# A change to a kernel

A Trainium2 kernel in raw Bass. Each change is traced through the code before it is run; then its result is given, and at the end why.

## The inputs

From the reference program:

~~~python
kernel_name = 'mk_audio_tower_d1_tok_audfeat256_8b3ab7'
~~~

The reference program's inputs, by name, type and shape:

~~~text
x: float32 [8, 3000, 256]
L0_tok_blur_kernel: float32 [3, 1, 256]
L0_attn_Wk: float32 [256, 256]
L0_attn_Wq: float32 [256, 256]
L0_attn_Wv: float32 [256, 256]
L0_attn_Wlr: float32 [256, 1]
L0_attn_blr: float32 [1]
L0_attn_Ws: float32 [2, 256, 256]
L0_attn_bs: float32 [2, 256]
L0_ffn_Wr: float32 [256, 8]
L0_ffn_br: float32 [8]
L0_ffn_W1: float32 [8, 256, 256]
L0_ffn_b1: float32 [8, 256]
L0_ffn_g1: float32 [8, 256]
L0_ffn_be1: float32 [8, 256]
L0_ffn_m1: float32 [8, 256]
L0_ffn_v1: float32 [8, 256]
L0_ffn_W2: float32 [8, 256, 256]
L0_ffn_b2: float32 [8, 256]
L0_ffn_g2: float32 [8, 256]
L0_ffn_be2: float32 [8, 256]
L0_ffn_m2: float32 [8, 256]
L0_ffn_v2: float32 [8, 256]
L0_ffn_Wo: float32 [8, 256, 256]
L0_ffn_bo: float32 [8, 256]
~~~

## The kernel

This version passes the check below. Parts that the changes do not touch are left out, as marked.

~~~python
from contextlib import ExitStack
import concourse.bass as bass
from concourse import mybir
F32 = mybir.dt.float32
F32R = mybir.dt.float32r
ALU = mybir.AluOpType
ACT = mybir.ActivationFunctionType
AX_X = mybir.AxisListType.X
B = 8
D = 256
KT = D // 128
TOK = 125
NJ = 12
TILES = B * NJ
TOKENS = NJ * TOK
CH = 4
CHUNKS = NJ // CH
E = 8
GRP = 4
NTOK = GRP * TOK
TP = TOK + 1
HI, LO = 0, 1
LR, WD, ADAM_EPS, MAX_ALR = 0.001, 0.01, 1e-8, 0.1
LN_EPS, BN_EPS = 1e-5, 1e-3
GRAD_SCALE = MAX_ALR * 2.0 / D
POOL, STATS, RSTD, NORM, X_T, LAYER0, LAYER1, BACK1, GRAD0 = -1, 1, 2, 3, 4, 5, 6, 7, 8
class Step:
    def __init__(self, b, t):
        self.b, self.t = b, t
    def has(self, lag):
        return not isinstance(self.b, int) or 0 <= NJ * self.b + self.t - lag < TILES
    def n(self, lag):
        return self.b * NJ + (self.t - lag + 1)
    def slot(self, lag, ring):
        return (self.t - lag) % ring
    def chunk(self, lag):
        return (self.t - lag) // CH
    def part(self, lag):
        return (self.t - lag) % CH
class Pace:
    def __init__(self, J, n):
        self.J, self.i = J, n
    def has(self, lag=0):
        return not isinstance(self.J, int) or 0 <= 16 * (self.J - 1) + self.i - lag < 16 * NJ
    def n(self, lag=0, per=1):
        return self.J * (16 * per) + per * (self.i - lag + 1 - 16)
    def expert(self, lag=0):
        return (self.i - lag) % E
    def group(self, lag=0):
        return (self.i - lag) // E % 2
    def tile(self, lag):
        b = self.i - lag
        return b if 0 <= b < B and not (isinstance(self.J, int) and self.J >= NJ) else None
    def m(self, b, per=1):
        return self.J * (B * per) + (b + 1) * per
    def has_m(self, b):
        return not isinstance(self.J, int) or self.J * B + b >= 0
def audio_tower(nc, x, blur, wk, wq, wv, wlr, blr, ws, bs, wr, br, w1, b1, g1, be1, m1, v1,
                w2, b2, g2, be2, m2, v2, wo, bo, out):
    h_dram = nc.dram_tensor("h_dram", (B, TOKENS, D), F32, kind="Internal").ap()
    q_dram = nc.dram_tensor("q_dram", (B, TOKENS, D), F32, kind="Internal").ap()
    with ExitStack() as keep:
        def sb_keep(name, shape, dt=F32):
            return keep.enter_context(nc.sbuf_tensor(name, shape, dt))
# ... lines 65 to 76 left out
        with ExitStack() as ex:
            def sb_ex(name, shape, dt=F32):
                return ex.enter_context(nc.sbuf_tensor(name, shape, dt))
# ... lines 80 to 82 left out
def gradient_sweep(nc, x, blur, wk, wq, wv, wlr, blr, ws, bs, norm1, norm2, h_dram, q_dram,
# ... lines 84 to 87 left out
    with ExitStack() as ctx:
        def sb(name, shape, dt=F32):
            return ctx.enter_context(nc.sbuf_tensor(name, shape, dt))
        def psum(name, shape):
            return ctx.enter_context(nc.psum_tensor(name, shape, F32))
        def sem(name):
            return ctx.enter_context(nc.semaphore(name))
# ... lines 95 to 117 left out
        hbuf = sb("hbuf", [TOK, CHUNKS, CH, D])
        qbuf = sb("qbuf", [TOK, 3, D])
        stats = sb("stats", [TOK, 2, 6])
        mv = sb("mv", [TOK, 2, 2])
# ... lines 122 to 130 left out
        x1 = sb("x1", [TOK, 2, D])
# ... lines 132 to 134 left out
        sg1 = sb("sg1", [TOK, 2, D])
        rate = sb("rate", [TOK, 4, 1])
        s1 = sb("s1", [TOK, 2, D])
# ... lines 138 to 153 left out
        p_v = psum("p_v", [128, 512])
        p_z1 = psum("p_z1", [128, 512])
# ... lines 156 to 170 left out
        tok_ops = sem("tok_ops")
        h_stored = [sem(f"h_stored{c}") for c in range(CHUNKS)]
        q_stored = [sem(f"q_stored{r}") for r in range(3)]
        stats_ready = sem("stats_ready")
        mv_ready = sem("mv_ready")
# ... lines 176 to 185 left out
        rate_ready = sem("rate_ready")
# ... lines 187 to 192 left out
        u_ready = sem("u_ready")
# ... lines 194 to 198 left out
        sg1_ready = sem("sg1_ready")
        s1_ready = sem("s1_ready")
        m1_ready = sem("m1_ready")
        f1_ready = sem("f1_ready")
        diff_ready = sem("diff_ready")
# ... lines 204 to 221 left out
        LOADS = 12
        TOK_OPS = 5
        def pool_slot(r):
            return 0 if r == 0 else 1 + (r - 1) % 8
        def gradient_steps(engine, step):
            for t in range(NJ):
                step(Step(0, t))
            with engine.Fori(1, B - 1) as b:
                for t in range(NJ):
                    step(Step(b, t))
            for t in range(NJ):
                step(Step(B - 1, t))
            for t in range(GRAD0):
                step(Step(B, t))
        with nc.Block() as block:
            @block.sync
            def _(sp):
                def load_rows(b, c):
                    one = slice(b, b + 1) if isinstance(b, int) else bass.ds(b, 1)
                    src = x_rows[one].rearrange("a p n -> p (a n)")
                    first, last = (8 * c + 2 if c else 0), min(8 * c + 10, 2 * NJ)
                    sp.dma_start(rows[:, first:last, :].rearrange("p r d -> p (r d)"),
                                 src[:, first * D:last * D]).then_inc(x_loaded[c], 16)
                    if c == CHUNKS - 1:
                        sp.dma_start(rows[0:TOK - 1, 2 * NJ:, :].rearrange("p r d -> p (r d)"),
                                     src[1:TOK, 0:2 * D]).then_inc(x_loaded[c], 16)
                        for r in (2 * NJ, 2 * NJ + 1):
                            sp.dma_start(rows[TOK - 1:TOK, r, :],
                                         src[TOK - 1:TOK, (2 * NJ - 1) * D:]).then_inc(x_loaded[c], 16)
# ... lines 251 to 269 left out
                def step(s):
                    b, t = s.b, s.t
                    if not isinstance(b, int) or b < B:
                        if not isinstance(b, int) or b < B - 1:
                            if t in (5, 9):
                                sp.wait_ge(pooled, s.n(0))
                                load_rows(b + 1, (t - 5) // CH)
                    if t == 0 and isinstance(b, int) and b == 0:
                        return
                    if t == 0 and (not isinstance(b, int) or b < B):
                        sp.wait_ge(pooled, s.n(1))
                        load_rows(b, CHUNKS - 1)
                    if s.has(STATS) and s.part(STATS) == CH - 1:
                        c = s.chunk(STATS)
                        sp.wait_ge(tok_ops, s.n(STATS) * TOK_OPS)
                        bb = b if c >= 0 else b - 1
                        one = slice(bb, bb + 1) if isinstance(bb, int) else bass.ds(bb, 1)
                        c = c % CHUNKS
                        sp.dma_start(h_tok[one].rearrange("a p n -> p (a n)")[:, c * CH * D:(c + 1) * CH * D],
                                     hbuf[:, c, :, :].rearrange("p u d -> p (u d)")).then_inc(h_stored[c], 16)
                    if s.has(LAYER0):
                        j = t - LAYER0
                        bb = b if j >= 0 else b - 1
                        one = slice(bb, bb + 1) if isinstance(bb, int) else bass.ds(bb, 1)
                        j = j % NJ
                        sp.wait_ge(q_copied, s.n(LAYER0))
                        sp.dma_start(q_tok[one].rearrange("a p n -> p (a n)")[:, j * D:(j + 1) * D],
                                     qbuf[:, j % 3, :]).then_inc(q_stored[j % 3], 16)
# ... lines 298 to 308 left out
            def _(po):
# ... lines 310 to 324 left out
                def tokenize(s):
# ... lines 326 to 331 left out
                    po.tensor_tensor(h, pool[:, pool_slot(2 * s.t), :], blur_w[:, 0, :],
                                     ALU.mult).then_inc(tok_ops, 1)
                    if s.has(1):
                        po.wait_ge(tok_ops, s.n(1) * TOK_OPS)
                    po.tensor_tensor(tap1[:, :], pool[:, pool_slot(2 * s.t + 1), :], blur_w[:, 1, :],
                                     ALU.mult).then_inc(tok_ops, 1)
                    po.tensor_tensor(tap2[:, :], pool[:, pool_slot(2 * s.t + 2), :], last,
                                     ALU.mult).then_inc(tok_ops, 1)
                    po.wait_ge(tok_ops, s.n(0) * TOK_OPS - 3)
                    po.tensor_tensor(h, h, tap1[:, :], ALU.add).then_inc(tok_ops, 1)
                    po.wait_ge(tok_ops, s.n(0) * TOK_OPS - 1)
                    po.tensor_tensor(h, h, tap2[:, :], ALU.add).then_inc(tok_ops, 1)
                def step(s):
                    if s.has(RSTD):
                        k = s.slot(RSTD, 2)
                        po.wait_ge(mv_ready, s.n(RSTD))
                        po.tensor_tensor(var_eps[:, k, :], mv[:, k, 1:2], ln_eps[0:TOK, :],
                                         ALU.add).then_inc(eps_added, 1)
                        po.wait_ge(eps_added, s.n(RSTD))
                        if s.has(RSTD + 2):
                            po.wait_ge(xn_ready, s.n(RSTD + 2))
                        po.tensor_tensor(rstd[:, k, :], var_eps[:, k, :], minus_half[0:TOK, 0:1],
                                         ALU.pow).then_inc(rstd_ready, 1)
                    if s.has(GRAD0):
                        k = s.slot(GRAD0, 2)
                        po.wait_ge(dz0h_ready, s.n(GRAD0))
                        if s.has(GRAD0 + 2):
                            po.wait_ge(g0_added, s.n(GRAD0 + 2))
                        po.tensor_tensor(dz0s[:, k, LO, :], dz0[:, k, :], dz0s[:, k, HI, :],
                                         ALU.subtract).then_inc(dz0l_ready, 1)
                    if s.has(NORM):
                        k, r = s.slot(NORM, 2), s.slot(NORM, 6)
                        po.wait_ge(xh_ready, s.n(NORM))
                        po.tensor_tensor(xs[:, r, LO, :], xn[:, k, :], xs[:, r, HI, :],
                                         ALU.subtract).then_inc(xl_ready, 1)
                    if s.has(0):
                        tokenize(s)
                    if s.has(LAYER0):
                        k = s.slot(LAYER0, 2)
                        po.wait_ge(m0_ready, s.n(LAYER0))
                        if s.has(LAYER0 + 4):
                            po.wait_ge(dz0_ready, s.n(LAYER0 + 4))
                        po.tensor_tensor(f0[:, s.slot(LAYER0, 4), :], sg0[:, k, :], m0[:, k, :],
                                         ALU.subtract).then_inc(f0_ready, 1)
                gradient_steps(po, step)
                count = [0]
                def link(ins):
                    count[0] += 1
                    ins.then_inc(bn_done, 1)
                    po.wait_ge(bn_done, count[0])
# ... lines 382 to 392 left out
            def _(act):
                def step(s):
                    if s.has(LAYER1):
# ... lines 396 to 399 left out
                        nc.scalar.activation(sg1[:, k, :], p_z1[0:TOK, 0:D],
                                             ACT.Sigmoid).then_inc(sg1_ready, 1)
                    if s.has(X_T):
                        act.wait_ge(xt_filled, s.n(X_T))
                        if s.has(X_T + 3):
                            act.wait_ge(q_filled, s.n(X_T + 3))
                        nc.scalar.copy(x_t[:, s.slot(X_T, 3)].rearrange("p h k t -> p (h k t)"),
                                       p_t[:, 0:4 * TP]).then_inc(xt_ready, 1)
# ... lines 408 to 413 left out
                    if s.has(NORM):
                        act.wait_ge(xn_ready, s.n(NORM))
                        if s.has(NORM + 6):
                            act.wait_ge(g0_added, s.n(NORM + 6))
                        nc.scalar.copy(xs[:, s.slot(NORM, 6), HI, :],
                                       xn[:, s.slot(NORM, 2), :]).then_inc(xh_ready, 1)
                    if s.has(LAYER0):
                        act.wait_ge(v_filled, s.n(LAYER0))
                        if s.has(LAYER0 + 4):
                            act.wait_ge(back_ready, s.n(LAYER0 + 4))
                        nc.scalar.activation(rate[:, s.slot(LAYER0, 4), :], p_v[0:TOK, D:D + 1], ACT.Sigmoid,
                                             bias=rate_bias[:, :]).then_inc(rate_ready, 1)
                    if s.has(LAYER1):
                        k = s.slot(LAYER1, 2)
# ... lines 428 to 431 left out
                    if s.has(LAYER0):
                        k, r = s.slot(LAYER0, 2), s.slot(LAYER0, 3)
                        act.wait_ge(x1_ready, s.n(LAYER0))
                        if s.has(LAYER0 + 3):
                            act.wait_ge(g1_added, s.n(LAYER0 + 3))
                        nc.scalar.copy(x1s[:, r, HI, :], x1[:, k, :]).then_inc(x1h_ready, 1)
                    if s.has(LAYER0):
                        act.wait_ge(q_filled, s.n(LAYER0))
                        if s.has(LAYER0 + 3):
                            i3 = (s.t - LAYER0) // 3
                            act.wait_ge(q_stored[s.slot(LAYER0, 3)], s.b * 64 + 16 * i3)
                        nc.scalar.copy(qbuf[:, s.slot(LAYER0, 3), :], p_z1[0:TOK, D:2 * D]).then_inc(q_copied, 1)
                    if s.has(LAYER1):
                        act.wait_ge(dz1t_filled, s.n(LAYER1))
# ... lines 446 to 455 left out
                    if s.has(BACK1):
                        k = s.slot(BACK1, 2)
                        act.wait_ge(dz0_ready, s.n(BACK1))
                        if s.has(BACK1 + 2):
                            act.wait_ge(g0_added, s.n(BACK1 + 2))
                        nc.scalar.copy(dz0s[:, k, HI, :], dz0[:, k, :]).then_inc(dz0h_ready, 1)
                gradient_steps(act, step)
                act.wait_ge(par_filled, 1)
                nc.scalar.copy(par_t[:, :, :].rearrange("p i c -> p (i c)"),
                               p_v[:, 0:10 * KT * E]).then_inc(par_ready, 1)
            @block.vector
            def _(dve):
                count = [0]
                def link(ins, s=chain):
                    count[0] += 1
                    ins.then_inc(s, 1)
                    dve.wait_ge(s, count[0])
                def split(high, low, src):
                    link(nc.vector.tensor_copy(high, src))
                    link(nc.vector.tensor_tensor(low, src, high, ALU.subtract))
                def pool_rows(s):
                    t = s.slot(POOL, NJ)
                    c = t // CH
                    b = s.b if s.t - POOL < NJ else s.b + 1
                    dve.wait_ge(x_loaded[c], (b + 1) * (64 if c == CHUNKS - 1 else 16))
                    if s.has(POOL + 3):
                        dve.wait_ge(tok_ops, s.n(POOL + 3) * TOK_OPS)
                    first, last = (2 * t + 1 if t else 0), 2 * t + 3
                    at = pool_slot(first)
                    nc.vector.tensor_tensor(pool[:, at:at + last - first, :], rows[:, first:last, :],
                                            rows[:, first + 1:last + 1, :], ALU.max).then_inc(pooled, 1)
                pool_rows(Step(0, POOL))
                dve.wait_ge(loaded, 16 * LOADS)
                dve.wait_ge(consts, 2)
                link(nc.vector.tensor_copy(eye_r[:, :], eye[:, 0:TP]))
                for p in (0, 32):
                    link(nc.vector.memset(bias_on[p:p + 1, :].bitcast(F32), 1.0))
                dve.wait_ge(setup_t, 1)
                link(nc.vector.tensor_copy(wk_t[:, :, :].rearrange("p k n -> p (k n)"), p_kz[:, :]))
                dve.sem_inc(wk_t_done, 1)
                split(w_v[:, HI, :, 0:D], w_v[:, LO, :, 0:D], raw_v[:, :, :])
                split(w_v[:, HI, :, D:], w_v[:, LO, :, D:], raw_lr[:, :, :])
                split(w_kz[:, HI, :, 0:D], w_kz[:, LO, :, 0:D], raw_k[:, :, :])
                dve.wait_ge(kw0_filled, 1)
                split(w_kz[:, HI, :, D:], w_kz[:, LO, :, D:], p_z1[:, :].rearrange("p (k n) -> p k n", k=KT))
                split(w_q[:, HI], w_q[:, LO], raw_q[:, :, :])
                split(w_1[:, HI], w_1[:, LO], raw_w[:, 1])
                split(bias_h[:, :, :], bias_l[:, :, :], raw_b[:, :, :])
                link(nc.vector.tensor_copy(bias[0:1], bias_h[0:1]))
                link(nc.vector.tensor_copy(bias[32:33], bias_l[32:33]))
                split(w_1t[:, HI].rearrange("p k n -> p (k n)"), w_1t[:, LO].rearrange("p k n -> p (k n)"),
                      p_dx[:, :])
                dve.sem_inc(setup_v, 1)
                def step(s):
                    if s.has(LAYER1):
                        k = s.slot(LAYER1, 2)
                        dve.wait_ge(sg1_ready, s.n(LAYER1))
                        nc.vector.tensor_tensor(s1[:, k, :], p_z1[0:TOK, 0:D], sg1[:, k, :],
                                                ALU.mult).then_inc(s1_ready, 1)
                    if s.has(NORM):
                        k = s.slot(NORM, 2)
                        h = hbuf[:, s.chunk(NORM) % CHUNKS, s.part(NORM), :]
                        dve.wait_ge(rstd_ready, s.n(NORM))
                        if s.has(NORM + 2):
                            dve.wait_ge(xl_ready, s.n(NORM + 2))
                        nc.vector.tensor_scalar(xn[:, k, :], h, mv[:, k, 0:1], rstd[:, k, :],
                                                ALU.subtract, ALU.mult).then_inc(xn_ready, 1)
                    if s.has(LAYER1):
                        k = s.slot(LAYER1, 2)
                        dve.wait_ge(s1_ready, s.n(LAYER1))
                        nc.vector.scalar_tensor_tensor(out=m1[:, k, :], in0=sg1[:, k, :], scalar=1.0,
                                                       in1=s1[:, k, :], op0=ALU.subtract,
                                                       op1=ALU.mult).then_inc(m1_ready, 1)
                        nc.vector.tensor_tensor(diff[:, k, :], u[:, k, :], s1[:, k, :],
                                                ALU.add).then_inc(diff_ready, 1)
                        dve.wait_ge(m1_ready, s.n(LAYER1))
                        nc.vector.tensor_tensor(f1[:, k, :], sg1[:, k, :], m1[:, k, :],
                                                ALU.subtract).then_inc(f1_ready, 1)
                    if s.has(LAYER1):
                        k = s.slot(LAYER1, 2)
                        dve.wait_ge(f1_ready, s.n(LAYER1))
                        if s.has(LAYER1 + 2):
                            dve.wait_ge(dz1l_ready, s.n(LAYER1 + 2))
                        nc.vector.scalar_tensor_tensor(out=dz1[:, k, :], in0=diff[:, k, :],
                                                       scalar=rate[:, s.slot(LAYER1, 4), :],
                                                       in1=f1[:, k, :], op0=ALU.mult,
                                                       op1=ALU.mult).then_inc(dz1_ready, 1)
                    if s.has(LAYER0):
                        k = s.slot(LAYER0, 2)
                        dve.wait_ge(sg0_ready, s.n(LAYER0))
                        nc.vector.tensor_tensor(s0[:, k, :], p_kz[0:TOK, D:2 * D], sg0[:, k, :],
                                                ALU.mult).then_inc(s0_ready, 1)
                    if s.has(LAYER1):
                        k = s.slot(LAYER1, 2)
                        dve.wait_ge(dz1h_ready, s.n(LAYER1))
                        nc.vector.tensor_tensor(dz1s[:, k, LO, :], dz1[:, k, :], dz1s[:, k, HI, :],
                                                ALU.subtract).then_inc(dz1l_ready, 1)
                    if s.has(LAYER0):
                        k = s.slot(LAYER0, 2)
                        dve.wait_ge(s0_ready, s.n(LAYER0))
                        if s.has(LAYER0 + 2):
                            dve.wait_ge(x1h_ready, s.n(LAYER0 + 2))
                        nc.vector.tensor_tensor(x1[:, k, :], p_kz[0:TOK, 0:D], s0[:, k, :],
                                                ALU.add).then_inc(x1_ready, 1)
                        nc.vector.scalar_tensor_tensor(out=m0[:, k, :], in0=sg0[:, k, :], scalar=1.0,
                                                       in1=s0[:, k, :], op0=ALU.subtract,
                                                       op1=ALU.mult).then_inc(m0_ready, 1)
                    if s.has(STATS):
                        h = hbuf[:, s.chunk(STATS) % CHUNKS, s.part(STATS), :]
                        dve.wait_ge(tok_ops, s.n(STATS) * TOK_OPS)
                        nc.vector.bn_stats(stats[:, s.slot(STATS, 2), :], h).then_inc(stats_ready, 1)
                    if s.has(LAYER0):
                        k = s.slot(LAYER0, 2)
                        dve.wait_ge(x1h_ready, s.n(LAYER0))
                        r = s.slot(LAYER0, 3)
                        nc.vector.tensor_tensor(x1s[:, r, LO, :], x1[:, k, :], x1s[:, r, HI, :],
                                                ALU.subtract).then_inc(x1l_ready, 1)
                    if s.has(STATS):
                        dve.wait_ge(stats_ready, s.n(STATS))
                    if s.has(POOL):
                        pool_rows(s)
                    if s.has(STATS):
                        k = s.slot(STATS, 2)
                        nc.vector.bn_aggr(mv[:, k, :], stats[:, k, :]).then_inc(mv_ready, 1)
                    if s.has(BACK1):
                        k = s.slot(BACK1, 2)
                        dve.wait_ge(dx_filled, s.n(BACK1))
                        nc.vector.scalar_tensor_tensor(out=back[:, k, :], in0=diff[:, k, :],
                                                       scalar=rate[:, s.slot(BACK1, 4), :],
                                                       in1=p_dx[0:TOK, 0:D],
                                                       op0=ALU.mult, op1=ALU.add).then_inc(back_ready, 1)
                    if s.has(LAYER0):
                        k = s.slot(LAYER0, 2)
                        dve.wait_ge(rate_ready, s.n(LAYER0))
                        nc.vector.tensor_tensor(u[:, k, :], x1[:, k, :], p_v[0:TOK, 0:D],
                                                ALU.subtract).then_inc(u_ready, 1)
                    if s.has(BACK1):
                        k = s.slot(BACK1, 2)
                        dve.wait_ge(back_ready, s.n(BACK1))
                        dve.wait_ge(f0_ready, s.n(BACK1))
                        if s.has(BACK1 + 2):
                            dve.wait_ge(dz0l_ready, s.n(BACK1 + 2))
                        nc.vector.tensor_tensor(dz0[:, k, :], back[:, k, :], f0[:, s.slot(BACK1, 4), :],
                                                ALU.mult).then_inc(dz0_ready, 1)
                gradient_steps(dve, step)
                count[0] = 0
                A = adam_v
                dve.wait_ge(g0_added, TILES)
                link(nc.vector.tensor_copy(g0_raw[:, :, :].rearrange("p k n -> p (k n)"), p_g0[:, :]), A)
                def adam(g, p, rows_=128, two=None):
                    mag_, ratio_, new = (t[0:rows_, :] if two is None else
                                         t[0:rows_, :].rearrange("p (l n) -> p l n", l=two)
                                         for t in (mag, ratio, stepped))
                    link(nc.vector.tensor_scalar(ratio_, g, GRAD_SCALE, None, ALU.mult), A)
                    link(nc.vector.scalar_tensor_tensor(out=mag_, in0=ratio_, scalar=-1.0, in1=ratio_,
                                                        op0=ALU.mult, op1=ALU.max), A)
                    link(nc.vector.tensor_scalar(mag_, mag_, ADAM_EPS, None, ALU.add), A)
                    link(nc.vector.reciprocal(mag_, mag_), A)
                    link(nc.vector.scalar_tensor_tensor(out=ratio_, in0=ratio_, scalar=LR, in1=mag_,
                                                        op0=ALU.mult, op1=ALU.mult), A)
                    link(nc.vector.scalar_tensor_tensor(out=new, in0=p, scalar=1.0 - LR * WD, in1=ratio_,
                                                        op0=ALU.mult, op1=ALU.subtract), A)
                    return new
                for l, grad in ((1, p_g1), (0, p_kz)):
                    if l == 0:
                        dve.wait_ge(adam_t, 1)
# ... lines 622 to 632 left out
            def _(pe):
# ... lines 634 to 649 left out
                def product(dst, left, right, start=True, stop=True):
                    n = 0
                    for k in range(KT):
                        for h, g in ((HI, HI), (HI, LO), (LO, HI)):
                            n += 1
                            last = mm(dst, left(h, k), right(g, k), start=start and n == 1,
                                      stop=stop and n == 3 * KT, skip_group_check=True)
                    return last
                def transposes(src):
                    for h in (HI, LO):
                        for k in range(KT):
                            at = (h * KT + k) * TP
                            last = mm(p_t[:, at:at + TP], src[:, h, k * 128:(k + 1) * 128],
                                      eye_r[0:TOK, :], start=True, stop=True, skip_group_check=True)
                    return last
                def gradient(dst, left, right, l, first, first_bias):
                    for m in range(KT):
                        for h, g in ((HI, HI), (HI, LO), (LO, HI)):
                            mm(dst[:, m * D:(m + 1) * D], left[:, h, m * 128:(m + 1) * 128],
                               right[:, g, :], start=first, stop=True, skip_group_check=True)
                            first = False
                    for g in (HI, LO):
                        last = mm(p_gb[:, l * D:(l + 1) * D], ones[:, :], right[:, g, :],
                                  start=first_bias, stop=True, skip_group_check=True)
                        first_bias = False
                    return last
                def step(s):
# ... lines 677 to 685 left out
                    if s.has(X_T):
                        pe.wait_ge(xl_ready, s.n(X_T))
                        if s.has(X_T + 1):
                            pe.wait_ge(xt_ready, s.n(X_T + 1))
                        if s.has(LAYER0 + 1):
                            pe.wait_ge(x1t_ready, s.n(LAYER0 + 1))
                        transposes(xs[:, s.slot(X_T, 6)]).then_inc(xt_filled, 1)
                    if s.has(LAYER0):
                        xt = x_t[:, s.slot(LAYER0, 3)]
# ... lines 695 to 701 left out
                        if s.has(LAYER0 + 1):
                            pe.wait_ge(u_ready, s.n(LAYER0 + 1))
                        product(p_v[0:TOK, 0:D + 2], lambda h, k: xt[:, h, k, 0:TOK],
                                lambda h, k: w_v[:, h, k, :]).then_inc(v_filled, 1)
                        if s.has(LAYER1):
                            pe.wait_ge(s1_ready, s.n(LAYER1))
                        product(p_z1[0:TOK, D:2 * D], lambda h, k: xt[:, h, k, 0:TOK],
                                lambda h, k: w_q[:, h, k, :]).then_inc(q_filled, 1)
                    if s.has(BACK1):
                        dt = dz1_t[:, s.slot(BACK1, 2)]
                        pe.wait_ge(dz1t_ready, s.n(BACK1))
                        if s.has(BACK1 + 1):
                            pe.wait_ge(back_ready, s.n(BACK1 + 1))
                        product(p_dx[0:TOK, 0:D], lambda h, k: dt[:, h, k, 0:TOK],
                                lambda h, k: w_1t[:, h, k, :]).then_inc(dx_filled, 1)
                    if s.has(LAYER1):
                        pe.wait_ge(dz1l_ready, s.n(LAYER1))
                        if s.has(X_T):
                            pe.wait_ge(xt_ready, s.n(X_T))
                        else:
                            pe.wait_ge(x1t_ready, s.n(LAYER1))
# ... lines 723 to 727 left out
                    if s.has(LAYER0):
# ... lines 729 to 731 left out
                        elif s.has(X_T):
                            pe.wait_ge(xt_ready, s.n(X_T))
                        transposes(x1s[:, s.slot(LAYER0, 3)]).then_inc(x1t_filled, 1)
                    if s.has(GRAD0):
                        pe.wait_ge(dz0l_ready, s.n(GRAD0))
                        gradient(p_g0, xs[:, s.slot(GRAD0, 6)], dz0s[:, s.slot(GRAD0, 2)], 0,
                                 known and s.b * NJ + s.t == GRAD0, False).then_inc(g0_added, 1)
                gradient_steps(pe, step)
                pe.wait_ge(par_loaded, 160)
                pe.wait_ge(u_ready, TILES)
                for i in range(10):
                    last = nc.tensor.transpose(p_v[:, i * KT * E:(i + 1) * KT * E], par[:, i, :],
# ... lines 744 to 751 left out
def block_sweep(nc, wr, br, ffn_raw, bo, h_dram, q_dram, out, ffn_w, bn_scale, bn_shift,
# ... lines 753 to 756 left out
    with ExitStack() as ctx:
        def sb(name, shape, dt=F32):
            return ctx.enter_context(nc.sbuf_tensor(name, shape, dt))
        def psum(name, shape):
            return ctx.enter_context(nc.psum_tensor(name, shape, F32))
        def sem(name):
            return ctx.enter_context(nc.semaphore(name))
# ... lines 764 to 784 left out
        stats = sb("stats2", [TOK, 6])
        mv = sb("mv2", [TOK, 2, 2])
# ... lines 787 to 830 left out
        mv_ready = sem("mv2_ready")
# ... lines 832 to 862 left out
        SOFT = 8
        ADDS = B - 1
# ... lines 865 to 867 left out
        RING = len(places)
        def raw(n):
            return places[n % RING].rearrange("p (k n) -> p k n", k=KT)
        def wait_low(engine, n):
            i, e = jobs[n]
            if i < 2:
                engine.wait_ge(w12_low, 2 * e + i + 1)
            else:
                engine.wait_ge(w3_low, e + 1)
        def weight_jobs(s, first):
            n = 3 * (s.i - first)
            return range(n, n + 3) if isinstance(s.J, int) and s.J == 0 and 0 <= n < len(jobs) else ()
        def macros(engine, step):
            for J in (0, 1):
                for n in range(16):
                    step(Pace(J, n))
            with engine.Fori(2, NJ) as J:
                for n in range(16):
                    step(Pace(J, n))
            for n in range(16):
                step(Pace(NJ, n))
            for n in range(2):
                step(Pace(NJ + 1, n))
        def retrieves(s):
            return not isinstance(s.J, int) or s.J < NJ
        def col(J, shift):
            j = J + shift
            return slice(j, j + 1) if isinstance(j, int) else bass.ds(j, 1)
        with nc.Block() as block:
            @block.sync
            def _(sp):
# ... lines 899 to 901 left out
                def load_queries(s, b):
                    if s.has_m(b - 4):
                        sp.wait_ge(q1_ready, s.m(b - 4))
                    sp.dma_start(qin[:, b % 4, :], q_j[b, col(s.J, 0)].rearrange("a p d -> p (a d)")
                                 ).then_inc(q_loaded[b % 4], 16)
                def load_tokens(s, b):
                    if s.has_m(b - 8) and s.has():
                        sp.wait_ge(acc_ready, s.J * B + (b + 1 - B))
                    sp.dma_start(res[:, b, :], h_j[b, col(s.J, 0)].rearrange("a p d -> p (a d)")
                                 ).then_inc(h_loaded[b], 16)
                def hand_over(s, g):
                    sp.wait_ge(xt_ready, s.m(GRP * g + GRP - 1))
                    if s.has():
                        sp.wait_ge(l1_filled, Pace(s.J, 8 * g + 7).n(0, 2))
                    at = slice(GRP * g, GRP * g + GRP)
                    sp.dma_start(xt_use[:, :, :, at, :].rearrange("p h k b t -> p (h k) (b t)").bitcast(F32),
                                 xt_new[:, :, :, at, :].rearrange("p h k b t -> p (h k) (b t)").bitcast(F32)
                                 ).then_inc(copied[g], 16)
                def store(s, g, shift):
                    sp.wait_ge(mixed, s.n(2, 4))
                    sp.dma_start(out_j[col(s.J, shift), :, GRP * g:GRP * g + GRP, :].rearrange("a p b d -> p (a b) d"),
                                 acc[:, GRP * g:GRP * g + GRP, :]).then_inc(out_stored[g], 16)
                def step(s):
                    if retrieves(s) and s.i < B:
                        load_queries(s, s.i)
                    if s.tile(2) is not None:
                        load_tokens(s, s.tile(2))
                    for n in weight_jobs(s, 0):
                        i, e = jobs[n]
                        if n >= RING:
                            wait_low(sp, n - RING)
                        sp.dma_start(raw(n), ffn_raw[i][e].rearrange("(k p) n -> p k n", p=128)
                                     ).then_inc(w_loaded[n % RING], 16)
                    if s.i == 1 and s.has(2):
                        store(s, 1, -2)
                    if s.i == 9 and s.has(2):
                        store(s, 0, -1)
                    if retrieves(s) and s.i == 10:
                        hand_over(s, 0)
                    if retrieves(s) and s.i == 15:
                        hand_over(s, 1)
# ... lines 943 to 946 left out
            def _(po):
                def step(s):
                    if s.has() and s.i in (1, 3):
                        g = s.i // 3
                        po.wait_ge(yb_ready, s.J)
                        if s.has(16):
                            po.wait_ge(out_stored[g], s.J * 16 - 16)
                        for b in range(GRP * g, GRP * g + GRP):
                            po.tensor_tensor(acc[:, b, :], res[:, b, :], yb[:, :], ALU.add).then_inc(acc_ready, 1)
                    b = s.tile(4)
                    if b is not None:
                        po.wait_ge(mv_ready, s.m(b))
                        po.tensor_tensor(var_eps[:, :], mv[:, b % 2, 1:2], ln_eps[0:TOK, :],
                                         ALU.add).then_inc(eps_added, 1)
                        po.wait_ge(eps_added, s.m(b))
                        if s.has_m(b - 2):
                            po.wait_ge(xn_ready, s.m(b - 2))
                        po.tensor_tensor(rstd[:, b % 2, :], var_eps[:, :], minus_half[0:TOK, 0:1],
                                         ALU.pow).then_inc(rstd_ready, 1)
                    b = s.tile(5)
                    if b is not None and b > 0:
                        po.wait_ge(xn_ready, s.m(b))
                        if b > 1:
                            po.wait_ge(feat_added, s.J * ADDS + (b - 1))
                        elif s.has_m(-1):
                            po.wait_ge(featl_ready, s.J)
                        po.tensor_tensor(feat[:, :], xn2[:, 0, :] if b == 1 else feat[:, :], xn2[:, b % 2, :],
                                         ALU.add).then_inc(feat_added, 1)
                    for n in weight_jobs(s, 1):
                        i, e = jobs[n]
                        if i < 2:
                            po.wait_ge(w_high, n + 1)
                            po.tensor_tensor(ffn_w[i][:, e, LO], raw(n), ffn_w[i][:, e, HI],
                                             ALU.subtract).then_inc(w12_low, 1)
                macros(po, step)
            @block.scalar
            def _(act):
# ... lines 984 to 996 left out
                def step(s):
                    b = s.tile(2)
# ... lines 999 to 1003 left out
                    b = s.tile(1)
# ... lines 1005 to 1010 left out
                    b = s.tile(0)
# ... lines 1012 to 1016 left out
                    b = s.tile(6)
# ... lines 1018 to 1036 left out
                    b = s.tile(4)
# ... lines 1038 to 1042 left out
                    b = s.tile(3)
# ... lines 1044 to 1051 left out
                    b = s.tile(2)
# ... lines 1053 to 1066 left out
                    b = s.tile(5)
# ... lines 1068 to 1080 left out
            def _(dve):
                dve.wait_ge(const_loaded, 48)
                nc.vector.tensor_copy(w_r[:, HI], raw_r[:, :, :]).then_inc(const_v, 1)
                dve.wait_ge(const_v, 1)
                nc.vector.tensor_tensor(w_r[:, LO], raw_r[:, :, :], w_r[:, HI], ALU.subtract).then_inc(const_v, 1)
                def mix(s, half):
                    e, g = s.expert(2), s.group(2)
                    dve.wait_ge(l3_filled, s.n(2, 2) - (1 - half))
                    for t in range(2):
                        b = GRP * g + 2 * half + t
                        if e == 0:
                            dve.wait_ge(acc_ready, s.J * B + (b + 1 - B - (B if s.i < 2 else 0)))
                        else:
                            dve.wait_ge(mixed, s.n(3, 4) - (3 - 2 * half - t))
                        nc.vector.scalar_tensor_tensor(out=acc[:, b, :], in0=p_3[half][0:TOK, t, :],
                                                       scalar=gate[:, e:e + 1], in1=acc[:, b, :],
                                                       op0=ALU.mult, op1=ALU.add).then_inc(mixed, 1)
                def low(s, lag, full, parts, high, low_):
                    for m in range(KT):
                        dve.wait_ge(high, s.n(lag, 2) - (KT - 1 - m))
                        nc.vector.tensor_tensor(parts[:, LO, m, :], full[:, m, 0:NTOK], parts[:, HI, m, :],
                                                ALU.subtract).then_inc(low_, 1)
                def soft(k, s, ins):
                    ins.then_inc(soft_v, 1)
                    dve.wait_ge(soft_v, s.J * SOFT + k)
                def step(s):
# ... lines 1107 to 1122 left out
                    b = s.tile(2)
                    if b is not None:
# ... lines 1125 to 1127 left out
                        nc.vector.tensor_tensor(rs[:, :], p_z[0:TOK, 0:D], rsg[:, 0, :],
                                                ALU.mult).then_inc(sa_ready, 1)
                        dve.wait_ge(sa_ready, s.m(b))
                        nc.vector.tensor_tensor(q1[:, b % 3, :], qin[:, b % 4, :], rs[:, :],
# ... lines 1132 to 1134 left out
                    b = s.tile(0)
                    if b is not None:
                        dve.wait_ge(qh_ready, s.m(b))
                        nc.vector.tensor_tensor(qs[:, LO, :], qin[:, b % 4, :], qs[:, HI, :],
                                                ALU.subtract).then_inc(ql_ready, 1)
                    if retrieves(s) and s.i == 15:
                        dve.wait_ge(logits_filled, s.J + 1)
# ... lines 1142 to 1156 left out
                    b = s.tile(4)
                    if b is not None:
                        dve.wait_ge(q1_ready, s.m(min(b + 2, B - 1)))
                        dve.wait_ge(sgb_ready, s.m(b))
                        nc.vector.tensor_tensor(rs[:, :], p_z[0:TOK, 0:D], rsg[:, 1, :],
                                                ALU.mult).then_inc(sb_ready, 1)
                        dve.wait_ge(sb_ready, s.m(b))
                        nc.vector.tensor_tensor(rs[:, :], q1[:, b % 3, :], rs[:, :],
# ... lines 1165 to 1171 left out
                    b = s.tile(2)
# ... lines 1173 to 1176 left out
                    b = s.tile(5)
# ... lines 1178 to 1184 left out
                    b4 = s.tile(4)
# ... lines 1186 to 1207 left out
            def _(pe):
                mm = nc.tensor.matmul
                def product(dst, left, right, start=True, stop=True):
                    n = 0
                    for k in range(KT):
                        for h, g in ((HI, HI), (HI, LO), (LO, HI)):
                            n += 1
                            last = mm(dst, left(h, k), right(g, k), start=start and n == 1,
                                      stop=stop and n == 3 * KT, skip_group_check=True)
                    return last
                def transposes(src):
                    for h in (HI, LO):
                        for k in range(KT):
                            at = (h * KT + k) * TP
                            last = mm(p_t[:, at:at + TP], src[:, h, k * 128:(k + 1) * 128],
                                      eye_r[0:TOK, :], start=True, stop=True, skip_group_check=True)
                    return last
                def weights_split(s, lag, layer):
                    if isinstance(s.J, int) and s.J == 1 and 0 <= s.i - lag < E:
                        wait_low(pe, 3 * (s.i - lag) + layer)
                def layer(s, lag, bank, w, rhs, filled):
                    e = s.expert(lag)
                    weights_split(s, lag, lag)
                    for m in range(KT):
                        cols = slice(m * 128, (m + 1) * 128)
                        product(bank[m][:, 0:NTOK], lambda h, k: w[:, e, h, k, cols], rhs).then_inc(filled, 1)
                def layer3(s, half):
                    e = s.expert(2)
                    weights_split(s, 2, 2)
                    if s.has(3):
                        pe.wait_ge(mixed, s.n(3, 4) - 2 * (1 - half))
                    for t in range(2):
                        at = (2 * half + t) * TOK
                        last = product(p_3[half][0:TOK, t, :], lambda h, k: h2s[:, h, k, at:at + TOK],
                                       lambda h, k: ffn_w[2][:, e, h, k, :])
                    last.then_inc(l3_filled, 1)
                def retrieval_layer(l, src, filled):
                    product(p_z[0:TOK, 0:D], lambda h, k: src[:, h, k, 0:TOK],
                            lambda h, k: new_w[:, l, h, k, :], stop=False)
                    mm(p_z[0:TOK, 0:D], bias_on[:, :], new_bias[:, l, :], start=False, stop=True,
                       skip_group_check=True).then_inc(filled, 1)
                def step(s):
# ... lines 1250 to 1260 left out
                    b = s.tile(2)
# ... lines 1262 to 1271 left out
                    b = s.tile(1)
# ... lines 1273 to 1283 left out
                    b = s.tile(6)
# ... lines 1285 to 1302 left out
                    b = s.tile(4)
# ... lines 1304 to 1310 left out
                    b = s.tile(3)
# ... lines 1312 to 1334 left out
_INS = ['x', 'L0_tok_blur_kernel', 'L0_attn_Wk', 'L0_attn_Wq', 'L0_attn_Wv', 'L0_attn_Wlr', 'L0_attn_blr',
# ... lines 1336 to 1338 left out
_OUTS = [((B, TOKENS, D), 'float32')]
def kernel(**inputs):
# ... lines 1341 to 1346 left out
    for name in _INS:
        a = _np.ascontiguousarray(inputs[name])
        arrays[f"in_{name}_dram"] = a
        args.append(nc.dram_tensor(f"in_{name}_dram", a.shape, _mybir.dt.from_np(a.dtype), kind="ExternalInput").ap())
    for i, (shape, dtype) in enumerate(_OUTS):
        dt = _mybir.dt.from_np(_np.dtype(dtype))
        args.append(nc.dram_tensor(f"out_{i}_dram", shape, dt, kind="ExternalOutput").ap())
# ... lines 1354 to 1358 left out
~~~

## The check

Each version is built for the chip and then run in the instruction-level simulator with its race detector on. The run must end, and the outputs must be finite and agree with the reference within bounds. A version can fail by a data race, a semaphore race, a deadlock, NaN or inf, wrong values, a read of memory that it has not written, or a refusal by the build. The simulator fills memory that was never written with NaN and refuses most reads of bytes that still belong to an earlier tile.

## Change 1, to the kernel above

~~~diff
--- before.py
+++ after.py
@@ -23,7 +23,7 @@
 LR, WD, ADAM_EPS, MAX_ALR = 0.001, 0.01, 1e-8, 0.1
 LN_EPS, BN_EPS = 1e-5, 1e-3
 GRAD_SCALE = MAX_ALR * 2.0 / D
-POOL, STATS, RSTD, NORM, X_T, LAYER0, LAYER1, BACK1, GRAD0 = -1, 1, 2, 3, 4, 5, 6, 7, 8
+POOL, STATS, AGGR, RSTD, NORM, X_T, LAYER0, LAYER1, BACK1, GRAD0 = -1, 1, 2, 2, 3, 4, 5, 6, 7, 8
 class Step:
     def __init__(self, b, t):
         self.b, self.t = b, t
@@ -507,11 +507,10 @@
                       p_dx[:, :])
                 dve.sem_inc(setup_v, 1)
                 def step(s):
-                    if s.has(LAYER1):
-                        k = s.slot(LAYER1, 2)
-                        dve.wait_ge(sg1_ready, s.n(LAYER1))
-                        nc.vector.tensor_tensor(s1[:, k, :], p_z1[0:TOK, 0:D], sg1[:, k, :],
-                                                ALU.mult).then_inc(s1_ready, 1)
+                    if s.has(POOL):
+                        pool_rows(s)
+                    if s.has(AGGR):
+                        dve.wait_ge(stats_ready, s.n(AGGR))
                     if s.has(NORM):
                         k = s.slot(NORM, 2)
                         h = hbuf[:, s.chunk(NORM) % CHUNKS, s.part(NORM), :]
@@ -520,12 +519,26 @@
                             dve.wait_ge(xl_ready, s.n(NORM + 2))
                         nc.vector.tensor_scalar(xn[:, k, :], h, mv[:, k, 0:1], rstd[:, k, :],
                                                 ALU.subtract, ALU.mult).then_inc(xn_ready, 1)
+                    if s.has(AGGR):
+                        k = s.slot(AGGR, 2)
+                        nc.vector.bn_aggr(mv[:, k, :], stats[:, k, :]).then_inc(mv_ready, 1)
+                    if s.has(LAYER1):
+                        k = s.slot(LAYER1, 2)
+                        dve.wait_ge(sg1_ready, s.n(LAYER1))
+                        nc.vector.tensor_tensor(s1[:, k, :], p_z1[0:TOK, 0:D], sg1[:, k, :],
+                                                ALU.mult).then_inc(s1_ready, 1)
+                    if s.has(LAYER1):
+                        k = s.slot(LAYER1, 2)
+                        dve.wait_ge(rate_ready, s.n(LAYER1))
+                        nc.vector.tensor_tensor(u[:, k, :], x1[:, k, :], p_v[0:TOK, 0:D],
+                                                ALU.subtract).then_inc(u_ready, 1)
                     if s.has(LAYER1):
                         k = s.slot(LAYER1, 2)
                         dve.wait_ge(s1_ready, s.n(LAYER1))
                         nc.vector.scalar_tensor_tensor(out=m1[:, k, :], in0=sg1[:, k, :], scalar=1.0,
                                                        in1=s1[:, k, :], op0=ALU.subtract,
                                                        op1=ALU.mult).then_inc(m1_ready, 1)
+                        dve.wait_ge(u_ready, s.n(LAYER1))
                         nc.vector.tensor_tensor(diff[:, k, :], u[:, k, :], s1[:, k, :],
                                                 ALU.add).then_inc(diff_ready, 1)
                         dve.wait_ge(m1_ready, s.n(LAYER1))
@@ -560,23 +573,12 @@
                         nc.vector.scalar_tensor_tensor(out=m0[:, k, :], in0=sg0[:, k, :], scalar=1.0,
                                                        in1=s0[:, k, :], op0=ALU.subtract,
                                                        op1=ALU.mult).then_inc(m0_ready, 1)
-                    if s.has(STATS):
-                        h = hbuf[:, s.chunk(STATS) % CHUNKS, s.part(STATS), :]
-                        dve.wait_ge(tok_ops, s.n(STATS) * TOK_OPS)
-                        nc.vector.bn_stats(stats[:, s.slot(STATS, 2), :], h).then_inc(stats_ready, 1)
                     if s.has(LAYER0):
                         k = s.slot(LAYER0, 2)
                         dve.wait_ge(x1h_ready, s.n(LAYER0))
                         r = s.slot(LAYER0, 3)
                         nc.vector.tensor_tensor(x1s[:, r, LO, :], x1[:, k, :], x1s[:, r, HI, :],
                                                 ALU.subtract).then_inc(x1l_ready, 1)
-                    if s.has(STATS):
-                        dve.wait_ge(stats_ready, s.n(STATS))
-                    if s.has(POOL):
-                        pool_rows(s)
-                    if s.has(STATS):
-                        k = s.slot(STATS, 2)
-                        nc.vector.bn_aggr(mv[:, k, :], stats[:, k, :]).then_inc(mv_ready, 1)
                     if s.has(BACK1):
                         k = s.slot(BACK1, 2)
                         dve.wait_ge(dx_filled, s.n(BACK1))
@@ -584,11 +586,10 @@
                                                        scalar=rate[:, s.slot(BACK1, 4), :],
                                                        in1=p_dx[0:TOK, 0:D],
                                                        op0=ALU.mult, op1=ALU.add).then_inc(back_ready, 1)
-                    if s.has(LAYER0):
-                        k = s.slot(LAYER0, 2)
-                        dve.wait_ge(rate_ready, s.n(LAYER0))
-                        nc.vector.tensor_tensor(u[:, k, :], x1[:, k, :], p_v[0:TOK, 0:D],
-                                                ALU.subtract).then_inc(u_ready, 1)
+                    if s.has(STATS):
+                        h = hbuf[:, s.chunk(STATS) % CHUNKS, s.part(STATS), :]
+                        dve.wait_ge(tok_ops, s.n(STATS) * TOK_OPS)
+                        nc.vector.bn_stats(stats[:, s.slot(STATS, 2), :], h).then_inc(stats_ready, 1)
                     if s.has(BACK1):
                         k = s.slot(BACK1, 2)
                         dve.wait_ge(back_ready, s.n(BACK1))
~~~

### Trace

1. The diff, hunk by hunk.
- Hunk 1: adds `AGGR` = 2; ten names, ten values; RSTD stays 2, the other lags are unchanged.
- Hunk 2: the DVE step now opens with `pool_rows(s)` and `dve.wait_ge(stats_ready, s.n(AGGR))`; the `s1` block leaves the top. Touches `pool`, `rows`, `pooled`, `tok_ops`, `x_loaded`.
- Hunk 3: after the NORM block come `bn_aggr` at lag 2 (`mv`, `stats`, `mv_ready`), the `s1` block (`p_z1`, `sg1`), and `u` at lag 6 (`x1`, `p_v`, `rate_ready`, `u_ready`); a `u_ready` wait precedes `diff`.
- Hunk 4: removes `bn_stats`, the `stats_ready` wait, `pool_rows` and `bn_aggr` at lag 1 from mid-step.
- Hunk 5: removes `u` at lag 5; `bn_stats` at lag 1 takes its place.

2. Numbering. With g = 12b + t, lag L handles tile g − L, and `s.n(L)` = g − L + 1. Steps run g = 0..103; tiles 0..95.

3. `pool_rows` at the top. Step g pools tile g+1 after `dve.wait_ge(tok_ops, s.n(POOL + 3) * TOK_OPS)`, that is (g−1)·5, tokenize of tile g−2, done in GpSimd step g−2. Can that close a cycle? GpSimd step g−2 needs `mv_ready` ≥ g−3 and `xh_ready`, both fed by DVE step g−2. Sync's `load_rows` waits on `pooled` at `s.n(0)` or `s.n(1)`, now raised earlier in the step. At t=11 the `x_loaded[0]` wait needs the load issued at sync step t=5. All are earlier steps, so no cycle. The waits of `tokenize` on `pooled` are left out.

4. `stats` and `bn_aggr`. `bn_stats` for tile g−1 writes slot (t−1)%2 at the end of step g; `bn_aggr` reads tile g−2 from slot t%2 after `stats_ready` ≥ g−1. At g=2: wait for 1, raised by step 1 for tile 0, slot 0. At g=97: tile 95, wait for 96, raised at g=96. The counts agree. Rewrite of slot t%2 comes at the end of step g+1 on the same engine; in between the DVE waits on `rstd_ready` ≥ g−1 (step g+1, NORM), which follows GpSimd's `mv_ready` ≥ g−1 wait. That chain orders the rewrite after the read.

5. `mv` ring of two. Step g: `xn` reads slot (t−3)%2, `bn_aggr` writes slot t%2, a different slot. The previous reader of slot t%2 is `xn` of tile g−4 in step g−1, and GpSimd's `var_eps` add of tile g−4, which precedes `rstd_ready` ≥ g−3, waited in step g−1. For `xn` of tile g−4: ACT copies it after `xn_ready` ≥ g−3 in its step g−1, and ACT's later `x1h_ready` increment of that step is waited by DVE step g−1 before `x1s` LO when LAYER0 is present. For g−1 < 5 that wait is absent: step 4 writes slot 0 for tile 2 while `xn` of tile 0 was issued in step 3 with only queue order and intervening instructions between them. This is a possible early write-after-read on one engine, kept open.

6. GpSimd RSTD timing. `po.wait_ge(mv_ready, s.n(RSTD))` at GpSimd step g needs `bn_aggr` of DVE step g. Before it DVE needs `tok_ops` (g−1)·5, `stats_ready`, `rstd_ready` ≥ g−2 (GpSimd step g−1) and `xl_ready` ≥ g−4 (GpSimd step g−2). None comes from GpSimd step g; the chain is acyclic.

7. `u` at lag 6: operands. `x1[:, k]` with k = (t−6)%2 was written in step g−1, and DVE waited `x1h_ready` ≥ g−5 there, which follows `x1_ready`. `p_v` holds tile g−6 until PE's LAYER0 product of step g, guarded by `pe.wait_ge(u_ready, s.n(LAYER0 + 1))` = g−5, exactly the count after the new `u` of step g. At g=6: `u` of tile 0 raises 1, PE waits for 1. At g=101: tile 95 raises 96 = TILES, which meets `pe.wait_ge(u_ready, TILES)`. ACT's read of `p_v[0:TOK, D:D + 1]` for tile g−6 ends before `rate_ready` ≥ g−5; its next read follows `v_filled` ≥ g−4, after `u_ready`. The bank has one engine at a time. One PSUM input, SBUF output: legal.

8. Does `u` close a cycle with PE? DVE step g reaches `u` after `sg1_ready` ≥ g−5, which needs the `p_z1` layer-1 product. That product is not in the printed PE lines; lines 677 to 685 and the ACT waits at 396 to 399 are left out. The printed `pe.wait_ge(s1_ready, s.n(LAYER1))` stands after the `v_filled` product; the only unprinted places after it are 723 to 731, so the ordering is not shown in full. If the `z1` fill precedes the `u_ready` wait, or lies in the previous step, there is no cycle. A fill after the `s1_ready` wait of the same step is impossible, since `s1` reads it, and no left-out lines lie between the `u_ready` wait and the `s1_ready` wait. So the fill precedes the `u_ready` wait. After PE's wait, DVE's earlier needs (step 6, `rate_ready` from ACT step g−1) do not depend on PE step g's later work. ACT step g issues `sg1` first. No cycle.

9. `diff` reading `u`. The Trainium skill (VectorE: DVE Perf Modes) says the drain does not make a same-engine read-after-write safe; `dve.wait_ge(u_ready, s.n(LAYER1))` supplies the semaphore at g−5. Closed.

10. Rewrites around `u`. `u[:, k]` is rewritten at step g+2; `diff` of step g read it, and `dz1` then reads `diff`, with `dz1h_ready` waited in step g, which is downstream. `x1[:, k]` is rewritten in step g+1 (tile g−4), after DVE's own `u_ready` ≥ g−5 wait, which covers `u`'s read. Previously DVE had no such wait, so this is tighter.

11. The moved `s1` block keeps `sg1_ready`. `rate` for `dz1`: slot (t−6)%4, now covered in the same step by `rate_ready` ≥ g−5. The removed blocks took the waits on `tok_ops`, `stats_ready` and `rate_ready` with them; each reappears at the new place with the matching lag.

12. `hbuf` reads. `bn_stats` of tile g−1 waits `tok_ops` ≥ g·5. `xn` of tile g−3 is covered by the earlier waits. Tokenize rewrites a chunk 12 tiles later; GpSimd step g has waited `mv_ready` ≥ g−1 and `xn_ready` ≥ g−3 by then, far past tile g−12. Tokenize of tile g−1 in GpSimd step g−1 needs nothing from the end of DVE step g.

13. Return to step 5, g=4. DVE step 4 waits `rstd_ready` ≥ 2, raised in GpSimd step 3 for tile 1; `s.has(RSTD + 2)` at g=3 is false, so no `xn_ready` wait precedes it. `xl_ready` wait needs `s.has(5)`, false at g=4. `stats_ready` ≥ 3 is raised by `bn_stats` of tile 2 at the end of DVE step 3, issued after `xn` of tile 0 on the same queue; the Trainium skill (PSUM — Partial Sum Buffer) gives the VectorE queue as strict FIFO and completion-attached increments. `bn_stats` itself follows `tok_ops` ≥ 15. So `dve.wait_ge(stats_ready, s.n(AGGR))` waits on a later DVE instruction than `xn`, which narrows this gap; g=5 and the tail steps have the same cover.

14. Weighing. No count disagrees, no cycle appears, no new operand is illegal. The riskiest new accesses are `bn_aggr` rewriting `mv` slot t%2, closed by `dve.wait_ge(stats_ready, s.n(AGGR))`, and `u` reading `p_v` a step later, closed by `pe.wait_ge(u_ready, s.n(LAYER0 + 1))`. A race report on the early `mv` rewrite remains possible but unlikely. The version is expected to pass.

Verdict before the run: it passes the check (chance of passing: 82 in 100).

### Result

The version passed the check.

## Why change 1 passed

A near version failed with a data race:

~~~text
RaceCondition: Single-core race (core 0)
READ(u) without proper synchronization with prior op WRITE(u) which is DVE instruction #50, but this READ is only synchronized with DVE instructions through #49.
Prior Instruction I-2637 : DVE TensorTensor wait:S[rate_ready]>=1 out=[dt.float32@u_set:[[512, 125], [1, 256]]] in=[dt.float32@x1_set:[[512, 125], [1, 256]], dt.float32@p_v_set:[[512, 125], [1, 256]]] op=AluOpType.subtract  update:S[u_ready]++1
Current Instruction I-2640 : DVE TensorTensor out=[dt.float32@diff_set:[[512, 125], [1, 256]]] in=[dt.float32@u_set:[[512, 125], [1, 256]], dt.float32@s1_set:[[512, 125], [1, 256]]] op=AluOpType.add  update:S[diff_ready]++1
~~~

From that version to this one:

~~~diff
--- before.py
+++ after.py
@@ -539,4 +539,5 @@
                                                        in1=s1[:, k, :], op0=ALU.subtract,
                                                        op1=ALU.mult).then_inc(m1_ready, 1)
+                        dve.wait_ge(u_ready, s.n(LAYER1))
                         nc.vector.tensor_tensor(diff[:, k, :], u[:, k, :], s1[:, k, :],
                                                 ALU.add).then_inc(diff_ready, 1)
~~~

The change moves `u` from lag 5 near the end of the DVE step to lag 6, where only the `m1` instruction stands between the write of `u[:, k, :]` and its read by `diff`. Both run on VectorE, and `dve.wait_ge(s1_ready, s.n(LAYER1))` covers only the `s1` write, issued just before `u`. The line that keeps it right is `dve.wait_ge(u_ready, s.n(LAYER1))`: at g=6 it waits for 1, raised by tile 0's `u`.

The near version lacks that line. Its message names the pair: I-2637 writes `u` as DVE instruction #50, and I-2640 reads it synchronized only through #49. The rule, as the message shows it for this VectorE pair: the read needs a wait or an explicit drain that covers the writer. In the original kernel `u` was written one step earlier, and the `s1_ready` wait, raised by a later DVE instruction, covered it.

The message and the Trainium skill (VectorE: DVE Perf Modes) differ here: the skill reports that one intervening DVE op removed the stale read in its measurements, and `m1` intervenes. Harm on a chip is not run.

The later PSUM read of `p_v` is protected from PE's next product by `pe.wait_ge(u_ready, s.n(LAYER0 + 1))`, the same count g−5.

The trace in hindsight. The forecast was right. Step 9 decided it, naming the `u_ready` wait. Step 10 is false at "Previously DVE had no such wait, so this is tighter": the original covered `u`'s read of `x1` through `dve.wait_ge(s1_ready, s.n(LAYER1))`, raised by a later DVE instruction of the next step. Step 5 is false at "with only queue order and intervening instructions between them": at g=4 `dve.wait_ge(stats_ready, s.n(AGGR))` waits for 3, raised by `bn_stats` of tile 2, a later DVE instruction than `xn` of tile 0, as step 13 then found. Steps 3 and 8 rested on left-out `tokenize`, PE and ACT lines. The pass settles, for the simulator, the `mv` doubt of steps 5 and 13 and the cycle question of step 8. Step 14 did not rank the `u` to `diff` read among the riskiest accesses.

To carry over. When a reordering brings a VectorE producer into the same step as its VectorE consumer, check that an explicit drain stands between them or that a wait before the consumer counts the producer itself or a later compute instruction of that engine, directly or through another engine that waited for it; a wait that covered the pair in the old order may now stop one instruction short.
